# A change to a kernel

A Trainium2 kernel in raw Bass. Each change is traced through the code before it is run; then its result is given, and at the end why.

## The inputs

From the reference program:

~~~python
kernel_name = 'mk_sandwich_d1_jaxref_r4_64e541'
~~~

The reference program's inputs, by name, type and shape:

~~~text
L0_attn_x: float32 [2, 2048, 256]
L0_attn_Wq: float32 [256, 256]
L0_attn_Wk: float32 [256, 256]
L0_attn_Wv: float32 [256, 256]
L0_attn_Wo: float32 [256, 256]
L0_attn_q_norm_w: float32 [16]
L0_attn_k_norm_w: float32 [16]
L0_ffn_w1_w: float32 [1024, 256]
L0_ffn_w1_s: float32 [1024]
L0_ffn_w2_w: float32 [1024, 256]
L0_ffn_w2_s: float32 [1024]
L0_ffn_h1_w: float32 [1024, 1024]
L0_ffn_h1_s: float32 [1024]
L0_ffn_h2_w: float32 [1024, 1024]
L0_ffn_h2_s: float32 [1024]
L0_ffn_w3_w: float32 [256, 1024]
L0_ffn_w3_s: float32 [256]
~~~

## The kernel

This version passes the check below. Parts that the changes do not touch are left out, as marked.

~~~python
# ... lines 1 to 3 stand in the diff
from concourse import mybir
F32 = mybir.dt.float32
F32R = mybir.dt.float32r
I32 = mybir.dt.int32
ALU = mybir.AluOpType
ACT = mybir.ActivationFunctionType
AX = mybir.AxisListType
P = 128
B, T, D = 2, 2048, 256
H, HD = 16, 16
HID = 1024
NT = B * T // P
TPB = T // P
DC = D // P
HC = HID // P
QH = 4
NU = B * H // QH
QW = 512
NQT = T // QW
KPQ = QW // P
PARTS = 4 * HD
ROWS = PARTS + 1
PAIRS = QH // 2
STRIP = 32
LN_EPS = 1e-5
RMS_EPS = 1e-6
MASKED = -1e30
TG = 4
NG = NT // TG
MAX_SCORE = 40.0
W_CHUNK = 2048
# ... lines 35 to 44 stand in the diff
    def __init__(self, nc, start):
        self.nc, self.at = nc, start
    def __call__(self, name, shape, dt=F32):
        t = self.nc.alloc_sbuf_tensor_at(name, shape, dt, offset=self.at)
        self.at += -(-4 * int(np.prod(shape[1:])) // 32) * 32
        return t
def turn_of(u, i, buffers):
    return (u * NGR + i) % buffers
def at(it, per, n):
    return it * per + n
def wait(eng, sem, value):
    if not isinstance(value, int) or value > 0:
        eng.wait_ge(sem, value)
# ... lines 58 to 60 left out
class Chain:
    def __init__(self, eng, passed, sem, base=0):
        self.eng, self.passed, self.sem, self.base, self.n = eng, passed, sem, base, 0
    def add(self, ins):
        self.n += 1
        ins.then_inc(self.sem, 1)
    def join(self):
        wait_apart(self.eng, self.passed, self.sem, self.base + self.n)
# ... lines 69 to 73 left out
def peeled(eng, n, body):
    body(0, True, False)
    with eng.Fori(1, n - 1) as it:
        body(it, False, False)
    body(n - 1, False, True)
def score_banks():
    out = []
    for qt in reversed(range(NQT)):
        banks, k0 = [], KPQ * qt
        for h in range(QH):
            banks.append(([(k0, h, 0, 512, 0)], [0]))
        for h in range(QH):
            banks.append(([(k0 + 1, h, 128, 384, 0), (k0 + 3, h, 384, 128, 384)], [0, 384]))
        for h in range(2):
            banks.append(([(k0 + 2, h, 256, 256, 0), (k0 + 2, h + 2, 256, 256, 256)], [0, 256]))
        for kb in reversed(range(k0)):
            for h in range(QH):
# ... lines 91 to 122 stand in the diff
    qk_parts = dram("qk_parts", [2, 2, B, H * HD, T])
    v_all = dram("v_all", [NU, P, TPB, QH * STRIP])
    neg_max = dram("neg_max", [B * H, T])
    attn_t = dram("attn_t", [B, H * HD, T])
    with ExitStack() as top:
        g = Shared()
        g.ctx = top
        g.passed = top.enter_context(nc.semaphore("passed"))
        g.k_in = [top.enter_context(nc.semaphore(f"k_in{i}")) for i in range(NQT)]
        g.q_in = [top.enter_context(nc.semaphore(f"q_in{i}")) for i in range(NQT)]
        g.wo_in = top.enter_context(nc.semaphore("wo_in"))
        g.v_in = [top.enter_context(nc.semaphore(f"v_in{i}")) for i in range(NQT)]
        g.psum = top.enter_context(nc.psum_tensor("psum", [P, 8 * QW], F32))
        g.bank = [g.psum[:, i * QW:(i + 1) * QW] for i in range(8)]
        arena = Arena(nc, -(-nc.sbuf_base // 32) * 32)
        g.ident = arena("ident", [P, P])
# ... lines 139 to 150 left out
        work = Arena(nc, work_at)
        g.QT = work("QT", [P, PAIRS, T], F32R)
        g.KT = work("KT", [P, PAIRS, T], F32R)
        g.V = work("V", [P, TPB, QH, STRIP])
        o_at = work.at
        g.o_sb = [work(f"o_sb{i}", [P, QW]) for i in range(2)]
        g.den = work("den", [P, QW])
        g.o_norm = [work(f"o_norm{i}", [P, QW]) for i in range(2)]
# ... lines 159 to 165 stand in the diff
        g.gate = [dense(f"gate{i}", [P, QW]) for i in range(2)]
        g.at_in = dense("at_in", [P, DC, QW])
        assert dense.at == o_at
        g.y = dense("y", [P, TG, D])
        g.ob = dense("ob", [P, TG, D])
        g.S3 = dense("S3", [P, D])
        assert dense.at <= staged_at
        dense.at = staged_at
        g.x_in = dense("x_in", [P, TG, D])
        g.xf = dense("xf", [P, TG, D])
        assert dense.at == probs_at
        g.hb_s = dense("hb_s", [P, 2, HC, QW], F32R)
        g.xfT = dense("xfT", [P, DC, QW])
        assert dense.at == work.at
        g.Wo = dense("Wo", [P, DC, D])
        g.S = dense("S_scales", [P, 4, HC])
# ... lines 182 to 194 left out
        first = prep(nc, g, Arena(nc, weights_at), work_at, Arena(nc, probs_at), Arena(nc, work.at), x, wq, wk, wv, qw, kw, cos, sin,
                     qk_parts, v_all)
        heads = attention(nc, g, x, wo, wffn, w1s, w2s, h1s, h2s, qk_parts, v_all, attn_t, first)
        layers = ffn(nc, g, Arena(nc, weights_at), wffn, w3s, x, qk_parts, v_all, neg_max, attn_t, out, heads)
        with nc.Block() as block:
            @block.sync
            def _(sp):
# ... lines 202 to 206 left out
            def _(pool):
# ... lines 208 to 211 left out
            def _(act):
# ... lines 213 to 217 left out
            def _(pe):
# ... lines 219 to 222 left out
            def _(dve):
# ... lines 224 to 227 left out
def prep(nc, g, low, low_end, middle, high, x, wq, wk, wv, qw, kw, cos, sin, qk_parts, v_all):
    ident, passed, bank = g.ident, g.passed, g.bank
    ctx = g.ctx
    def sem(name):
        return ctx.enter_context(nc.semaphore(name + "_p"))
    hi = low("hi", [P, 2, 4, QW], F32R)
    lo = low("lo", [P, 2, 4, QW], F32R)
    X = middle("X", [P, NPIECE * TG, D])
# ... lines 236 to 249 left out
    S = high("S", [P, TPB, HD // 2])
# ... lines 251 to 263 left out
    p_tq = [bank[6 + i].rearrange("p (c t) -> p c t", t=P) for i in range(2)]
    x_in = [sem(f"x_in{i}") for i in range(NPIECE)]
# ... lines 266 to 279 left out
    xnT_ready = sem("xnT_ready")
# ... lines 281 to 291 left out
    lo_ready = sem("lo_ready")
# ... lines 293 to 297 left out
    def piece_of(it):
        return NQT - 1 - it % NQT
    def batch_of(it):
        return it // NQT
    xv = x.rearrange("(n j p) d -> n p j d", j=TG, p=P)
    def sync(sp):
        def load_x(it):
            sp.dma_start(X[:, it * TG:(it + 1) * TG, :], xv[batch_of(it) * NQT + piece_of(it)]).then_inc(x_in[it], 16)
# ... lines 306 to 314 stand in the diff
        def store_v(it):
            keys = slice(piece_of(it) * KPQ, (piece_of(it) + 1) * KPQ)
            units = slice(batch_of(it) * H // QH, (batch_of(it) + 1) * H // QH)
            sp.wait_ge(v_ready, at(it, TG, TG))
            sp.dma_start(v_all[units].rearrange("u p k e -> p u k e")[:, :, keys],
                         vst[it % 2][:]).then_inc(v_out[it % 2], 16)
        def store_parts(it):
            for part, (buf, ready) in enumerate(((hi, hi_ready), (lo, lo_ready))):
                sp.wait_ge(ready, at(it, TG, TG))
                for qk in range(2):
                    dst = qk_parts[part, qk, batch_of(it)].rearrange("(c p) t -> p c t", p=P)[
                        :, :, piece_of(it) * QW:(piece_of(it) + 1) * QW]
                    sp.dma_start(dst, buf[:, it % 2, 2 * qk:2 * qk + 2, :].bitcast(F32)).then_inc(parts_out[it % 2], 16)
        def load(it):
            sp.wait_ge(parts_out[it % 2], (it // 2 + 1) * 64)
            sp.wait_ge(v_out[it % 2], (it // 2 + 1) * 16)
            load_pair_piece(sp, qk_parts, g.QT, g.KT, 0, piece_of(it), g.q_in[piece_of(it)], g.k_in[piece_of(it)])
            load_v_piece(sp, v_all, g.V, 0, piece_of(it), g.v_in[piece_of(it)])
# ... lines 333 to 340 left out
    def gpsimd(pool):
        pool.memset(ident[:], 0.0).then_inc(ident_ready, 1)
# ... lines 343 to 346 left out
        pool.affine_select(out=ident[:], in_=ident[:], compare_op=ALU.not_equal, fill=1.0, base=0,
                           pattern=[[-1, P]], channel_multiplier=1).then_inc(ident_ready, 1)
        for buf in vst:
            pool.memset(buf[:], 1.0).then_inc(pads_ready, 1)
        for n in range(NTILE):
# ... lines 352 to 356 left out
            wait(pool, tq_ready, n - 1)
# ... lines 358 to 361 left out
    def put_hi(act, n):
        s, it, j = n % 2, n // TG, n % TG
        act.wait_ge(tq_ready, n + 1)
        wait(act, parts_out[it % 2], it // 2 * 64)
        nc.scalar.copy(hi[:, it % 2, :, j * P:(j + 1) * P], p_tq[s]).then_inc(hi_ready, 1)
# ... lines 367 to 418 left out
    def vector(dve):
        step = Chain(dve, passed, dve_step)
        def stats(n, i):
            nc.vector.bn_stats(g_stats[:, i, :], X[:, n * TG + i, :]).then_inc(stat_step, 1)
        def aggregate(n, i0=0, i1=TG):
            wait_apart(dve, passed, stat_step, 2 * n * TG + i0 + i1)
            for i in range(i0, i1):
                nc.vector.bn_aggr(g_mv[:, i, :], g_stats[:, i, :]).then_inc(stat_step, 1)
            wait_apart(dve, passed, stat_step, 2 * n * TG + 2 * i1)
            dve.nop().then_inc(var_ready, 1)
        def factors_of(n, i0, i1, count):
            dve.wait_ge(std_ready, count)
            nc.vector.reciprocal(norm[:, n, 0, i0:i1], g_std[:, i0:i1]).then_inc(rstd_ready, 1)
            wait_apart(dve, passed, rstd_ready, count)
# ... lines 433 to 435 left out
            wait_apart(dve, passed, norm_ready, count)
        def factors(n):
            factors_of(n, 0, TG, n + 2)
        def some_stats(n, i0, i1, landed):
            dve.wait_ge(landed, 16)
            for i in range(i0, i1):
                stats(n, i)
            aggregate(n, i0, i1)
# ... lines 444 to 466 left out
        def put_lo(n):
            s, it, j = n % 2, n // TG, n % TG
            dve.wait_ge(hi_ready, n + 1)
            wait(dve, parts_out[it % 2], it // 2 * 64)
            nc.vector.tensor_tensor(lo[:, it % 2, :, j * P:(j + 1) * P], p_tq[s],
                                    hi[:, it % 2, :, j * P:(j + 1) * P].bitcast(F32),
                                    ALU.subtract).then_inc(lo_ready, 1)
        for n in range(NTILE):
            s, it, j = n % 2, n // TG, n % TG
            if 0 < it < NPIECE - 2:
                if j == 0:
                    dve.wait_ge(x_in[it + 2], 16)
                if j < 2:
                    stats(it + 2, 2 * j)
                    stats(it + 2, 2 * j + 1)
                elif j == 2:
                    aggregate(it + 2)
                else:
# ... lines 485 to 492 stand in the diff
            dve.wait_ge(sq_ready, n + 1)
            wait(dve, rms_ready, n - 1)
            nc.vector.tensor_reduce(ms[:, s, :], sq[:, s, :].rearrange("p (g d) -> p g d", d=HD),
                                    AX.X, ALU.add).then_inc(ms_ready, 1)
            wait(dve, rc_ready, n - 1)
            rotate(nc, p_qk[s], ra[:, s, :], rb[:, s, :], T1[:, pos], T2[:, pos]).then_inc(rb_ready, 1)
            dve.wait_ge(rms_ready, n + 1)
            wait(dve, rd_ready, n - 1)
            nc.vector.reciprocal(ri[:, s, :], rms[:, s, :]).then_inc(ri_ready, 1)
            if n == 0:
                some_stats(1, 0, TG, x_in[1])
# ... lines 504 to 506 left out
        for n in (NTILE - 2, NTILE - 1):
# ... lines 508 to 510 left out
            nc.vector.tensor_copy(hi[:, it % 2, :, j * P:(j + 1) * P], p_tq[s]).then_inc(hi_ready, 1)
            put_lo(n)
    def turn_x(pe, n):
        s = n % 2
        pe.wait_ge(xn_ready, n + 1)
        wait(pe, xnT_ready, n - 1)
        for c in range(DC):
            ins = pe.transpose(p_tp[s][:, c, :], xn[:, s, c * P:(c + 1) * P], ident[:])
        ins.then_inc(xt_ready, 1)
    def turn_qk(pe, n):
        s = n % 2
        pe.wait_ge(rd_ready, n + 1)
        wait(pe, lo_ready, n - 1)
# ... lines 524 to 533 stand in the diff
            s = n % 2
            if 0 < n < NTILE - 1:
                turn_x(pe, n + 1)
            pe.wait_ge(xnT_ready, n + 1)
            wait(pe, rb_ready, n - 1)
            for c in range(DC):
                pe.matmul(p_qk[s], xnT[:, s, c, :], W[:, c, 0:2 * D], start=(c == 0), stop=(c == DC - 1))
            wait(pe, v_ready, n - 1)
            if n == 0:
                pe.wait_ge(w_in[1], 16)
            for c in range(DC):
# ... lines 545 to 550 stand in the diff
    parts = Shared()
    parts.sync, parts.gpsimd, parts.scalar, parts.vector, parts.tensor = sync, gpsimd, scalar, vector, tensor
    parts.turn_qk, parts.n = turn_qk, NTILE
    parts.v_ready, parts.xnT_ready, parts.rb_ready, parts.sq_ready, parts.lo_ready = (
        v_ready, xnT_ready, rb_ready, sq_ready, lo_ready)
    return parts
def rotate(nc, qk, ra, rb, t1, t2):
# ... lines 558 to 560 left out
    for a in range(2):
        ins = nc.vector.tensor_tensor(
            rb4[:, :, :, a * half:(a + 1) * half], qk4[:, :, :, (1 - a) * half:(2 - a) * half],
            t2[:, :, a * half:(a + 1) * half].unsqueeze(2).to_broadcast([P, 2, H, half]), ALU.mult)
    return ins
def load_v_piece(sp, v_all, V, u, piece, landed):
    keys = slice(piece * KPQ, (piece + 1) * KPQ)
    sp.dma_start(V[:, keys], v_all.rearrange("u p k (h e) -> u p k h e", e=STRIP)[u, :, keys]).then_inc(landed, 16)
def load_quad_piece(sp, qk_parts, QT, KT, u, piece, landed):
    b, quad = u // (H // QH), u % (H // QH)
    for side, rows in ((0, (0, 0, 1, 1)), (1, (0, 1, 0, 1))):
# ... lines 572 to 576 left out
def load_pair_piece(sp, qk_parts, QT, KT, u, piece, q_in, k_in):
    b, quad = u // (H // QH), u % (H // QH)
    for side, rows in ((1, (0, 1, 0, 1)), (0, (0, 0, 1, 1))):
        for half in range(2):
            for r, part in enumerate(rows):
# ... lines 582 to 585 left out
                sp.dma_start(dst, src).then_inc((q_in, k_in)[side], 16)
def load_shift(sp, neg_max, QT, u, piece, landed):
    src = neg_max.rearrange("(u o h) t -> u o h t", h=QH, o=1)[u, :, :, piece * QW:(piece + 1) * QW]
    sp.dma_start(QT[4 * HD:ROWS, :, piece * QW:(piece + 1) * QW].bitcast(F32), src).then_inc(landed, 16)
def unbounded_attention(nc, g, s_, qk_parts, v_all, neg_max, attn_t):
    ident, passed, ctx = g.ident, g.passed, g.ctx
    def sem(name):
        return ctx.enter_context(nc.semaphore(name + "_u"))
    QS = s_("QS", [P, QH, T], F32R)
    KS = s_("KS", [P, QH, T], F32R)
    V = s_("V_u", [P, TPB, QH, STRIP])
# ... lines 597 to 605 left out
    p_s = [g.psum[:, i * T:(i + 1) * T] for i in range(2)]
# ... lines 607 to 628 left out
    items = [(qt, kb, h, max(0, kb - KPQ * qt) * P) for qt in range(NQT)
             for kb in [*range(KPQ * qt, KPQ * (qt + 1)), *range(KPQ * qt)] for h in range(QH)]
    NI = len(items)
    cuts = [kb >= KPQ * qt for qt, kb, _, _ in items]
    NCUT = sum(cuts)
    ends = [max(n for n, item in enumerate(items) if item[0] == qt) for qt in range(NQT)]
# ... lines 635 to 689 left out
    def tensor(pe):
        with unbounded(pe):
            pe.wait_ge(consts_r, 2)
            pe.wait_ge(ones_ready, 1)
            with pe.Fori(0, NU) as u:
                pe.wait_ge(loaded, at(u, NLOAD, NLOAD))
                for n in range(NR):
                    h, qb = n // TPB, n % TPB
                    buf = p_s[n % 2]
# ... lines 699 to 712 left out
                for i, (qt, kb, h, q0) in enumerate(items):
# ... lines 714 to 721 left out
                    if kb == KPQ * qt and h == 0:
                        pe.wait_ge(raw_ready, at(u, NQT, qt + 1))
                    pe.matmul(p_out[h * STRIP:(h + 1) * STRIP, q0:QW], V[:, kb, h, :], prob[:, 0:w],
                              start=(kb == KPQ * qt), stop=(kb == (KPQ * qt - 1 if qt else 3)),
                              skip_group_check=True).then_inc(used, 1)
                pe.wait_ge(raw_ready, at(u, NQT, NQT + 1))
    def vector(dve):
        with unbounded(dve):
            dve.wait_ge(consts, 2)
            nc.vector.tensor_copy(future[:], future_f[:]).then_inc(consts_r, 1)
            nc.vector.tensor_copy(ident_r[:], ident[:]).then_inc(consts_r, 1)
            dve.nop().then_inc(mx_ready, 2)
            dve.nop().then_inc(raw_ready, 1)
            dve.nop().then_inc(fin_ready, 1)
            with dve.Fori(0, NU) as u:
# ... lines 737 to 742 left out
                nc.vector.tensor_scalar(neg[:], p_s[0][0:NR, 0:P], -1.0, None, ALU.mult).then_inc(neg_ready, 1)
                dve.wait_ge(neg_out, at(u, 16, 16))
                for qt in range(NQT):
                    dve.wait_ge(used, at(u, NI, ends[qt] + 1))
                    wait_apart(dve, passed, fin_ready, at(u, NQT, qt + 1))
                    nc.vector.tensor_copy(o_raw[:], p_out).then_inc(raw_ready, 1)
                    wait_apart(dve, passed, raw_ready, at(u, NQT, qt + 2))
                    nc.vector.stream_shuffle(o_den[:], o_raw[:], [HD] * STRIP).then_inc(den_ready, 1)
                    wait_apart(dve, passed, den_ready, at(u, NQT, qt + 1))
                    nc.vector.reciprocal(o_den[:], o_den[:]).then_inc(rden_ready, 1)
                    wait_apart(dve, passed, rden_ready, at(u, NQT, qt + 1))
                    dve.wait_ge(fin_out, at(u, NQT * QH * 16, (qt + 1) * QH * 16))
                    nc.vector.tensor_tensor(o_fin[:], o_raw[:], o_den[:], ALU.mult).then_inc(fin_ready, 1)
    parts = Shared()
    parts.sync, parts.gpsimd, parts.scalar, parts.tensor, parts.vector = sync, gpsimd, scalar, tensor, vector
    return parts
def attention(nc, g, x, wo, wffn, w1s, w2s, h1s, h2s, qk_parts, v_all, attn_t, prepared):
    QT, KT, V, q_in, k_in, v_in, passed, bank = g.QT, g.KT, g.V, g.q_in, g.k_in, g.v_in, g.passed, g.bank
    ctx = g.ctx
# ... lines 762 to 772 stand in the diff
    o_copied = sem("o_copied")
    den_ready = sem("den_ready")
    rden_ready = sem("rden_ready")
    o_ready = sem("o_ready")
    o_out = [sem(f"o_out{i}") for i in range(2)]
    NDMA = 8 * 16
    p_flag = p_o[1][0:1, 0:1]
    END = NU - 1
    s_in = sem("s_in")
    at_in = sem("at_in_0")
    x_in = sem("x_in_0")
# ... lines 784 to 797 left out
    def project_tile(pe, j):
# ... lines 799 to 804 left out
        for c in range(DC):
            ins = pe.matmul(y_0(j), g.at_0[:, c, j * P:(j + 1) * P], g.Wo[:, c, :], start=(c == 0), stop=(c == DC - 1))
        ins.then_inc(y_made, 1)
    def turn_pair(pe, b):
        pe.wait_ge(xf_ready, 2 * b + 2)
        if b == 0:
            pe.wait_ge(o_copied, at(END, NQT, 3))
        else:
            pe.wait_ge(xs_ready, 2)
        for j in (0, 1):
            for c in range(DC):
                col = (j * DC + c) * P
                ins = pe.transpose(p_o[0][:, col:col + P], g.xf[:, 2 * b + j, c * P:(c + 1) * P], g.ident[:])
        ins.then_inc(xt_ready, 1)
    def early(pe, i):
        if i == FLAG_AT:
            pe.wait_ge(o_copied, at(END, NQT, 2))
# ... lines 822 to 832 left out
    def mix_pair(dve, step, b):
        pair = slice(2 * b, 2 * b + 2)
# ... lines 835 to 858 left out
    def put_rstd(pool, k):
        b, n = k // 2, k % 2
        pair = slice(2 * b, 2 * b + 2)
# ... lines 862 to 864 left out
    def store_outputs(sp, u, i, load):
        piece = NQT - 1 - i
# ... lines 867 to 870 left out
        for h in range(QH):
            sp.dma_start(attn_t[b].rearrange("(q h d) t -> q h d t", h=QH, d=HD)[
                quad, h, :, piece * QW:(piece + 1) * QW],
                o_norm[i % 2][h * STRIP:h * STRIP + HD, :]).then_inc(o_out[i % 2], 16)
    def load_chunk(sp, chunk):
        sp.dma_start(staged[:], wffn[chunk]).then_inc(w_in, 16)
    def sync(sp):
        for s in range(2):
            sp.nop().then_inc(o_out[s], 64)
# ... lines 880 to 882 left out
        def load_qk(u, piece):
            wait_apart(sp, passed, scores_ready, at(u, NGR, LAST[piece] + 1))
# ... lines 885 to 887 left out
        def body(u, chunks, last):
            for i, piece in enumerate(reversed(range(NQT))):
                if not last:
                    load_qk(u, piece)
                store_o(u, i, not last)
                if i == 0 and chunks > 0:
                    load_weights(2 * u + 1)
                if i == NQT - 1 and chunks > 1:
                    load_weights(2 * u + 2)
        with sp.Fori(0, W_CHUNKS // 2) as u:
            body(u, 2, False)
        body(W_CHUNKS // 2, 0, False)
        assert W_CHUNKS // 2 == END - 2
        for s in range(2):
            sp.wait_ge(o_out[s], (NU // B * NQT // 2 + 1) * 64)
# ... lines 903 to 905 left out
        load_x(sp, g, x, 0, x_in)
        for i, w in enumerate((w1s, w2s, h1s, h2s)):
            sp.dma_start(g.S[:, i, :], w).then_inc(s_in, 16)
        body(END - 1, 0, False)
        for i in range(NQT - 1):
            store_o(END, i, False)
    def sync_end(sp):
        store_outputs(sp, END, NQT - 1, False)
# ... lines 914 to 1037 stand in the diff
            nc.vector.stream_shuffle(den[:], o_sb[i % 2][:], [HD] * STRIP).then_inc(den_ready, 1)
        def invert(u, i):
            dve.wait_ge(den_ready, at(u, NQT, i + 1))
            nc.vector.reciprocal(den[:], den[:]).then_inc(rden_ready, 1)
        def norm_o(u, i):
            dve.wait_ge(rden_ready, at(u, NQT, i + 1))
# ... lines 1044 to 1058 left out
        def body(u, chunks):
            for i in range(NQT):
                copy_o(u, i)
                spread_den(u, i)
                invert(u, i)
                norm_o(u, i)
                if i < chunks:
                    for quarter in range(4):
                        round_weights(2 * u + i, quarter)
# ... lines 1068 to 1072 left out
        nc.vector.tensor_reduce(g.worst[:], g.w_diff[:], AX.X, ALU.max).then_inc(worst_ready, 1)
        body(END - 1, 0)
        put_flag(dve)
        step = Chain(dve, passed, step_m)
# ... lines 1077 to 1097 left out
    parts.o_copied, parts.probs_used = o_copied, probs_used
# ... lines 1099 to 1105 left out
def project(pe, g, banks, y_made):
    for j in range(TG):
        for c in range(DC):
            ins = pe.matmul(banks[j // 2][:, (j % 2) * D:(j % 2 + 1) * D], g.at_in[:, c, j * P:(j + 1) * P],
                            g.Wo[:, c, :], start=(c == 0), stop=(c == DC - 1))
        ins.then_inc(y_made, 1)
def turn_xf(pe, g, banks, xt_ready):
    for j in range(TG):
        for c in range(DC):
            col = ((j % 2) * DC + c) * P
            ins = pe.transpose(banks[j // 2][:, col:col + P], g.xf[:, j, c * P:(c + 1) * P], g.ident[:])
# ... lines 1117 to 1135 left out
def ln_stats(nc, g, step, n, tile, var_ready, j0=0, j1=TG):
# ... lines 1137 to 1144 left out
def ln_apply(nc, g, step, n, tile, out, j0=0, j1=TG):
# ... lines 1146 to 1151 left out
def mix_again(nc, g, x, attn_t, banks, tag):
    passed = g.passed
    def sem(name):
        return g.ctx.enter_context(nc.semaphore(name + tag))
    at_in = sem("at_in")
    x_in = sem("x_in")
    split = sem("split")
    y_made = sem("y_made")
    step_m = sem("step")
# ... lines 1161 to 1180 left out
        step = Chain(dve, passed, step_m)
# ... lines 1182 to 1205 left out
def ffn(nc, g, low, wffn, w3s, x, qk_parts, v_all, neg_max, attn_t, out, heads):
    passed, S, S3, xfT, xs, x2 = g.passed, g.S, g.S3, g.xfT, g.xs, g.x2
    gate, y, ob, temp, ha, hb, ha_s, hb_s = g.gate, g.y, g.ob, g.temp, g.ha, g.hb, g.ha_s, g.hb_s
    N_TEMP = len(temp)
    if True:
        def sem(name):
            return g.ctx.enter_context(nc.semaphore(name + "_ffn"))
        NBK = 6
# ... lines 1214 to 1216 left out
        bank = g.bank[:NBK]
# ... lines 1218 to 1222 left out
        x_in = sem("x_in_f")
# ... lines 1224 to 1248 left out
        def weights(Wx):
            flat = Wx[:].rearrange("p q e -> p (q e)")
            cut, mats = 0, []
            for rows, cols in ((D, HID), (D, HID), (HID, D), (HID, HID), (HID, HID)):
                size = rows // P * cols
# ... lines 1254 to 1256 left out
        def meet(eng):
            eng.nop().then_inc(met, 1)
            eng.wait_ge(met, 5)
        def by_inputs(eng, program, *general):
            eng.wait_ge(heads.fine_ready, 1)
# ... lines 1262 to 1269 left out
        if True:
            def sync(sp):
                sp.nop().then_inc(out_done, 16)
                def store(turn):
                    sp.dma_start(ov[turn], ob[:]).then_inc(out_done, 16)
                def body(it, first, last):
                    if not last:
                        wait_apart(sp, passed, y_made, at(it, TG, TG))
                        load_at(sp, g, attn_t, (it + 2) % NG, at_in)
                    if not first:
                        wait_apart(sp, passed, ob_ready, it)
                        store(it - 1)
                    if not last:
                        wait_apart(sp, passed, step_m, at(it, MIX_STEPS, MIX_X2))
                        load_x(sp, g, x, (it + 2) % NG, x_in)
                        wait_apart(sp, passed, blocks_ready, it + 1)
                        place_blocks(sp, y[:].rearrange("p j d -> p (j d)"), xfT[:], xt_in)
                def end_heads(sp):
                    heads.sync_end(sp)
                    sp.dma_start(S3[:], w3s.partition_broadcast(P)).then_inc(s3_in, 16)
                def program(exact):
                    if not exact:
                        for i in range(W_CHUNKS):
# ... lines 1293 to 1299 stand in the diff
                    if exact:
                        end_heads(sp)
                    peeled(sp, NG, body)
                    for b in range(2):
                        pair = slice(2 * b, 2 * b + 2)
                        sp.wait_ge(ob_ready, NG + b)
                        sp.dma_start(ov[NG - 1, :, pair], ob[:, pair]).then_inc(out_done, 16)
# ... lines 1307 to 1309 left out
                    sp.wait_ge(x_in, NG * 16)
# ... lines 1311 to 1313 left out
            def tensor(pe):
# ... lines 1315 to 1324 left out
                def program(exact):
                    W1, W2, W3, H1, H2 = weights(g.Wr if exact else g.Wf)
                    order = [(p, c) for p in range(2) for c in range(HC - 1)] + [(0, HC - 1), (1, HC - 1)]
# ... lines 1328 to 1330 left out
                    def body(it, first, last):
                        n = 0
                        def use(width, steps, *more):
                            nonlocal n
                            products = (steps,) + more
                            cuts = [range(len(steps) - 2), range(len(steps) - 2, len(steps))] if more else [range(len(steps))]
                            for ks in cuts:
                                for u, product in enumerate(products):
                                    if ks.start == 0:
                                        wait_read(it, n + u - NBK)
                                    for k in ks:
# ... lines 1342 to 1344 left out
                                        ins = pe.matmul(bank[(n + u) % NBK][:, 0:width], w, m, start=(k == 0),
                                                        stop=(k == len(product) - 1))
                                    if ks.stop == len(product):
                                        ins.then_inc(pe_ready, 1)
                            n += len(products)
                        pe.wait_ge(xs_ready, at(it, 2 * DC, 2 * DC))
                        for m in range(HC):
                            for W in (W1, W2):
                                col = slice(m * P, (m + 1) * P)
# ... lines 1354 to 1362 left out
                        for layer, (W, src_s, src) in enumerate(((H1, ha_s, ha), (H2, hb_s, hb))):
# ... lines 1364 to 1366 left out
                            for m in range(HC):
                                col = slice(m * P, (m + 1) * P)
# ... lines 1369 to 1394 left out
                    def body(it, first, last):
                        for m in range(HC):
                            n = 2 * m
                            act.wait_ge(pe_ready, at(it, USES, n + 1))
                            act.wait_ge(h1_ready, at(it, HC, m + 1))
                            nc.scalar.activation(gate[m % 2][:], bank[n % NBK][:], ACT.Silu,
                                                 scale=S[:, 0, m:m + 1]).then_inc(gate_ready, 1)
                        if not first:
                            tail(it - 1)
                        if not last:
                            for k in range(2):
                                act.wait_ge(var_m, at(it, 2, k + 1))
                                nc.scalar.activation(g.sd[:, k], g.mv[:, k, :, 1], ACT.Sqrt).then_inc(std_m, 1)
                        for layer, whole_out in ((2, hb), (3, ha)):
                            for m in range(HC):
                                n = layer * HC + m
                                k = (layer - 1) * HC + m
                                act.wait_ge(pe_ready, at(it, USES, n + 1))
                                if exact:
                                    act.wait_ge(parts_ready, at(it, NPARTS, 2 * k + 2))
                                dst = temp[k % N_TEMP][:] if exact else whole_out[:, m, :]
                                nc.scalar.activation(dst, bank[n % NBK][:], ACT.Gelu,
                                                     scale=S[:, layer, m:m + 1]).then_inc(h23_ready, 1)
# ... lines 1418 to 1572 left out
~~~

## The check

Each version is built for the chip and then run in the instruction-level simulator with its race detector on. The run must end, and the outputs must be finite and agree with the reference within bounds. A version can fail by a data race, a semaphore race, a deadlock, NaN or inf, wrong values, a read of memory that it has not written, or a refusal by the build. The simulator fills memory that was never written with NaN and refuses most reads of bytes that still belong to an earlier tile. The race detector takes semaphore waits and drains, with what follows from them, as order. Queue order serves between TensorE's matmuls and transposes, except in the row-tile case below; on another engine it does not order a compute instruction's write after an earlier compute instruction's read, whatever the distance. It also counts as data races, when nothing orders them, two engines on one PSUM bank and 32-partition quadrant, reads included; two matmuls from different row tiles of one tiling mode into one bank and quadrant; and two Pool instructions in which different Q7 cores both read or both write the same 16 partitions, the cores being counted from each operand's start partition. A wait on an engine's compute instruction covers its earlier compute instructions. Most reads of SBUF or PSUM bytes last written under another tensor's name are refused, padding included.

## Change 1, to the kernel above

~~~diff
--- before.py
+++ after.py
@@ -1,3 +1,4 @@
+import itertools
 from contextlib import ExitStack
 import numpy as np
 import concourse.bass as bass
@@ -35,10 +36,10 @@
 W_CHUNKS = (2 * D * HID + 2 * HID * HID + HID * D) // P // W_CHUNK
 WSTEPS = 12
 NPIECE = B * NQT
-FLAG_AT = 6
-PROJECT_AT = (12, 14, 22, 24)
-TURN_AT = (38, 48)
-WARM = 24
+FLAG_AT = 5
+PROJECT_AT = (9, 11, 15, 16)
+TURN_AT = (25, 30)
+WARM = 26
 class Shared:
     pass
 class Arena:
@@ -91,32 +92,74 @@
                 banks.append(([(kb, h, 0, 512, 0)], []))
         out.append((qt, banks))
     return out
+def score_pairs():
+    out = []
+    for qt, banks in score_banks():
+        banks = [[item + (item[0] >= KPQ * qt,) for item in items] for items, _ in banks]
+        out += [(qt, banks[i:i + 2]) for i in range(0, len(banks), 2)]
+    return out
+def half_of(items, second):
+    out = []
+    for kb, h, q0, w, c, tri in items:
+        c0, c1 = max(c, second * QW // 2), min(c + w, (second + 1) * QW // 2)
+        if c0 < c1:
+            out.append((kb, h, q0 + c0 - c, c1 - c0, c0 - second * QW // 2, tri and c0 == c))
+    return out
+PAIRS_OF_BANKS = score_pairs()
+NTRIPLE = 22
 def score_groups():
+    def placed(p, items, col):
+        return [(p, (kb, h, q0, w, col + c, tri)) for kb, h, q0, w, c, tri in items]
+    def begins(p):
+        qt, (first, _) = PAIRS_OF_BANKS[p]
+        return first[0][0] == KPQ * qt
     groups = []
-    for qt, banks in score_banks():
-        assert len(banks) % 2 == 0
-        for i in range(0, len(banks), 2):
-            groups.append((qt, banks[i:i + 2], i == len(banks) - 2))
+    for t in range(NTRIPLE):
+        three = range(3 * t, 3 * t + 3)
+        cut = [p for p in (3 * t + 1, 3 * t + 2) if not begins(p)][0]
+        _, (low, high) = PAIRS_OF_BANKS[cut]
+        for second, p in enumerate(p for p in three if p != cut):
+            _, (first, last) = PAIRS_OF_BANKS[p]
+            groups.append((3, [placed(p, first, 0) + placed(cut, half_of(low, second), 3 * QW // 2),
+                               placed(cut, half_of(high, second), QW) + placed(p, last, 2 * QW)]))
+    for p in range(3 * NTRIPLE, len(PAIRS_OF_BANKS)):
+        _, (first, last) = PAIRS_OF_BANKS[p]
+        groups.append((2, [placed(p, first, 0), placed(p, last, QW)]))
     return groups
-def in_turn(banks):
-    out = []
-    for k in range(2):
-        for n, (items, _) in enumerate(banks):
-            out += [(n, item) for item in items[k:k + 1]]
+def in_step(queues):
+    queues, work, out = [list(q) for q in queues], [0] * len(queues), []
+    while any(queues):
+        n = min((work[n], n) for n in range(len(queues)) if queues[n])[1]
+        work[n] += queues[n][0][1][3]
+        out.append(queues[n].pop(0))
     return out
-GROUPS = score_groups()
+def value_units():
+    units = []
+    for qt in reversed(range(NQT)):
+        mine = [p for p, pair in enumerate(PAIRS_OF_BANKS) if pair[0] == qt]
+        cuts = [mine[0:2], mine[2:4], mine[4:5]] + [mine[p:p + 2] for p in range(5, len(mine), 2)]
+        units += [(qt, cut, n == 0, n == len(cuts) - 1) for n, cut in enumerate(cuts)]
+    return units
+GROUPS = [(size, in_step(rows)) for size, rows in score_groups()]
+UNITS = value_units()
 NGR = len(GROUPS)
-NPB = 9
-NSB = 3
-LAG = 4
-assert NGR % 2 == 0
-HAS_TRI = [any(tri for _, tri in banks) for _, banks, _ in GROUPS]
+NUN = len(UNITS)
+NPB = 6
+NSB = 2
+LAG = 2
+assert NGR % 2 == 0 and NPB % 2 == 0
+PIECES = [[(i, (n, item)) for i, (_, products) in enumerate(GROUPS) for n, item in products if n in cut]
+          for _, cut, _, _ in UNITS]
+UNIT_GROUP = [max(i for i, _ in pieces) for pieces in PIECES]
+GROUP_UNIT = [max(k for k, pieces in enumerate(PIECES) if any(i == n for n, _ in pieces)) for i in range(NGR)]
+HAS_TRI = [any(item[5] for _, item in products) for _, products in GROUPS]
 NMASK = sum(HAS_TRI)
-FIRST = {}
-for _i, (_qt, _banks, _) in enumerate(GROUPS):
-    for _items, _ in _banks:
-        FIRST.setdefault(_items[0][0] // KPQ, _i)
-LAST = {qt: i for i, (qt, _, ends) in enumerate(GROUPS) if ends}
+IN_GROUP = [({PAIRS_OF_BANKS[p][0] for p, _ in products}, {item[0] // KPQ for _, item in products})
+            for _, products in GROUPS]
+FIRST = {piece: min(i for i in range(NGR) if piece in IN_GROUP[i][1]) for piece in range(NQT)}
+QFIRST = {qt: min(i for i in range(NGR) if qt in IN_GROUP[i][0]) for qt in range(NQT)}
+LAST = {qt: max(i for i in range(NGR) if qt in IN_GROUP[i][0]) for qt in range(NQT)}
+LAST_UNIT = {qt: max(k for k, unit in enumerate(UNITS) if unit[0] == qt) for qt in range(NQT)}
 def build(nc, x, wq, wk, wv, wo, qw, kw, cos, sin, wffn, w1s, w2s, h1s, h2s, w3s, out):
     def dram(name, shape):
         return nc.dram_tensor(name, shape, F32, kind="Internal").ap()
@@ -159,7 +202,7 @@
         staged_at = work.at
         g.staged = work("staged", [P, W_CHUNK])
         probs_at = work.at
-        g.probs = [work(f"probs{i}", [P, 2 * QW]) for i in range(NPB)]
+        g.probs = [work(f"probs{i}", [P, 3 * QW]) for i in range(NPB)]
         dense = Arena(nc, work_at)
         ha_at = dense.at
         g.ha_s = dense("ha_s", [P, 2, HC, QW], F32R)
@@ -306,9 +349,9 @@
         def load_w(j, w):
             sp.dma_start(W[:, :, j * D:(j + 1) * D], w.rearrange("(c p) n -> p c n", p=P)).then_inc(w_in[j // 2], 16)
         sp.dma_start(X[:, 0:1], xv[piece_of(0), :, 0:1]).then_inc(x_first, 16)
-        sp.dma_start(X[:, 1:TG], xv[piece_of(0), :, 1:TG]).then_inc(x_in[0], 16)
         load_w(0, wq)
         load_w(1, wk)
+        sp.dma_start(X[:, 1:TG], xv[piece_of(0), :, 1:TG]).then_inc(x_in[0], 16)
         load_w(2, wv)
         for it in range(1, NPIECE):
             load_x(it)
@@ -485,8 +528,13 @@
                     factors(it + 2)
             if n == 1:
                 factors(1)
+                dve.wait_ge(x_in[2], 16)
+                stats(2, 0)
+                stats(2, 1)
             if n == 2:
-                some_stats(2, 0, TG, x_in[2])
+                stats(2, 2)
+                stats(2, 3)
+                aggregate(2)
             if n == 3:
                 factors(2)
             pos = piece_of(it) * TG + j
@@ -524,10 +572,12 @@
         for c in range(4):
             ins = pe.transpose(p_tq[s][:, c, :], rd[:, s, c * P:(c + 1) * P], ident[:])
         ins.then_inc(tq_ready, 1)
+    def warm_up(pe, times):
+        for _ in range(times):
+            pe.transpose(p_tq[1][:, 0, :], ident[:], ident[:])
     def tensor(pe):
         pe.wait_ge(ident_ready, 2)
-        for _ in range(WARM):
-            pe.transpose(p_tq[1][:, 0, :], ident[:], ident[:])
+        warm_up(pe, WARM)
         turn_x(pe, 0)
         pe.wait_ge(w_in[0], 32)
         for n in range(NTILE):
@@ -545,6 +595,7 @@
                 ins = pe.matmul(p_v[s], xnT[:, s, c, :], W[:, c, 2 * D:3 * D], start=(c == 0), stop=(c == DC - 1))
             ins.then_inc(qkv_ready, 1)
             if n == 0:
+                warm_up(pe, 8)
                 turn_x(pe, 1)
             if n >= 2:
                 turn_qk(pe, n - 2)
@@ -762,11 +813,12 @@
     def sem(name):
         return ctx.enter_context(nc.semaphore(name))
     o_sb, den, o_norm, staged, probs = g.o_sb, g.den, g.o_norm, g.staged, g.probs
-    p_s = [g.psum[:, 2 * QW * i:2 * QW * (i + 1)] for i in range(NSB)]
+    p_s = [g.psum[:, 3 * QW * i:3 * QW * (i + 1)] for i in range(NSB)]
     p_o = [bank[6], bank[7]]
     w_in = sem("w_staged")
     w_step = sem("w_step")
     scores_ready = sem("scores_ready")
+    half_ready = sem("half_ready")
     probs_ready = sem("probs_ready")
     masked = sem("masked")
     probs_used = sem("probs_used")
@@ -914,124 +966,133 @@
         for s in range(2):
             sp.wait_ge(o_out[s], (NU * NQT // 2 + 1) * 64)
     def gpsimd(pool):
-        def mask(buf, kinds):
-            b0 = 0
-            while b0 < len(kinds):
-                tri, m = kinds[b0], b0 + 1
-                if len(tri) == 1:
-                    while m < len(kinds) and kinds[m] == tri:
-                        m += 1
-                    v = buf[:, b0 * QW:m * QW].rearrange("p (n c) -> p n c", c=QW)[:, :, 0:P]
-                elif tri:
-                    v = buf[:, b0 * QW:m * QW].rearrange("p (a c) -> p a c", c=P)[
-                        :, 0:tri[1] // P + 1:tri[1] // P, :]
-                if tri:
-                    ins = nc.gpsimd.affine_select(out=v, in_=v, compare_op=ALU.is_ge, fill=0.0, base=0,
-                                                  pattern=[[0, v.shape[1]], [1, P]],
-                                                  channel_multiplier=-1)
-                b0 = m
+        def mask(buf, windows):
+            windows = sorted(windows)
+            while windows:
+                run = windows[:1]
+                for w in windows[1:]:
+                    even = list(itertools.takewhile(windows.__contains__, itertools.count(windows[0], w - windows[0])))
+                    run = max(run, even, key=len)
+                step = run[1] - run[0] if len(run) > 1 else P
+                v = buf.rearrange("p (n c) -> p n c", c=P)[:, run[0] // P:run[-1] // P + 1:step // P, :]
+                ins = nc.gpsimd.affine_select(out=v, in_=v, compare_op=ALU.is_ge, fill=0.0, base=0,
+                                              pattern=[[0, v.shape[1]], [1, P]], channel_multiplier=-1)
+                windows = [w for w in windows if w not in run]
             return ins
         def put_mask(u, i):
             wait_apart(pool, passed, probs_ready, at(u, NGR, i + 1 + NSB))
-            mask(probs[turn_of(u, i, NPB)], [tuple(tri) for _, tri in GROUPS[i][1]]).then_inc(masked, 1)
+            mask(probs[turn_of(u, i, NPB)], [item[4] for _, item in GROUPS[i][1] if item[5]]).then_inc(masked, 1)
         MASKS = [i for i in range(NGR) if HAS_TRI[i]]
         pool.memset(g.ones[:], 1.0).then_inc(ones_ready, 1)
         for u in range(END):
             for i in MASKS:
                 put_mask(u, i)
         for i in MASKS:
-            if i > LAST[NQT - 1] and i == min(k for k in MASKS if k > LAST[NQT - 1]):
+            if i == QFIRST[NQT - 2]:
                 for k in range(4):
                     put_rstd(pool, k)
             put_mask(END, i)
     def scalar(act):
         nc.scalar.activation(g.warm[:], g.ident[:, 0:1], ACT.Exp)
         act.nop().then_inc(probs_ready, NSB)
+        def units_of(n):
+            return n // NGR * NUN + GROUP_UNIT[n % NGR] + 1 if n >= 0 else 0
         def body(u):
-            for i, (qt, banks, ends) in enumerate(GROUPS):
-                n = len(banks) * QW
+            for i, (size, _) in enumerate(GROUPS):
+                n = size * QW
                 act.wait_ge(scores_ready, at(u, NGR, i + 1))
-                act.wait_ge(probs_used, at(u, NGR, i + 1))
+                wait(act, probs_used, units_of(u * NGR + i - NPB))
                 nc.scalar.activation(probs[turn_of(u, i, NPB)][:, 0:n], p_s[turn_of(u, i, NSB)][:, 0:n],
                                      ACT.Exp).then_inc(probs_ready, 1)
         for u in range(NU):
             body(u)
     def tensor(pe):
-        pe.nop().then_inc(probs_used, NPB)
         def scores(u, i):
-            qt, banks, _ = GROUPS[i]
             for piece in range(NQT):
                 if i == FIRST[piece]:
                     pe.wait_ge(k_in[piece], at(u, NDMA, NDMA))
-            if i == 0 or GROUPS[i - 1][0] != qt:
-                pe.wait_ge(q_in[qt], at(u, NDMA, NDMA))
+            for qt in range(NQT):
+                if i == QFIRST[qt]:
+                    pe.wait_ge(q_in[qt], at(u, NDMA, NDMA))
             pe.wait_ge(probs_ready, at(u, NGR, i + 1))
-            for n, (kb, h, q0, w, c) in in_turn(banks):
+            size, products = GROUPS[i]
+            middle = [(p, item) for p, item in products if size == 3 and item[4] // QW == 1]
+            uppers = sum(item[1] % 2 for _, item in middle)
+            assert all(item[1] % 2 for _, item in middle[:uppers])
+            for p, (kb, h, q0, w, c, tri) in products:
+                qt = PAIRS_OF_BANKS[p][0]
                 rows = slice((h % 2) * PARTS, (h % 2 + 1) * PARTS)
-                ins = pe.matmul(p_s[turn_of(u, i, NSB)][:, n * QW + c:n * QW + c + w],
+                k = middle.index((p, (kb, h, q0, w, c, tri))) if (p, (kb, h, q0, w, c, tri)) in middle else None
+                if k is not None and k == uppers:
+                    pe.wait_ge(half_ready, at(u, 2 * NTRIPLE, i + 1))
+                ins = pe.matmul(p_s[turn_of(u, i, NSB)][:, c:c + w],
                                 KT[rows, h // 2, kb * P:(kb + 1) * P],
                                 QT[rows, h // 2, qt * QW + q0:qt * QW + q0 + w],
                                 start=True, stop=True)
+                if k is not None and k == uppers - 1:
+                    ins.then_inc(half_ready, 1)
             ins.then_inc(scores_ready, 1)
-        def values(u, i, last=False):
-            qt, banks, ends = GROUPS[i]
+        def values(u, unit):
+            qt, cut, begins, _ = UNITS[unit]
             order = NQT - 1 - qt
-            if i == 0 or GROUPS[i - 1][0] != qt:
+            i = UNIT_GROUP[unit]
+            if begins:
                 pe.wait_ge(o_copied, at(u, NQT, order + 1))
-                if last and order == 1:
+                if u == 0 and unit == 0:
+                    pe.wait_ge(prepared.lo_ready, prepared.n)
+                if u == END and order == 1:
                     pe.wait_ge(y_used, 2)
-                if last and order == 2:
+                if u == END and order == 2:
                     pe.wait_ge(xs_ready, 4)
             if qt == NQT - 1:
-                piece = min(kb for items, _ in banks for kb, *_ in items) // KPQ
+                piece = min(item[0] for _, (_, item) in PIECES[unit]) // KPQ
                 pe.wait_ge(v_in[piece], at(u, 16, 16))
             pe.wait_ge(probs_ready, at(u, NGR, i + 1 + NSB))
-            if HAS_TRI[i]:
-                pe.wait_ge(masked, at(u, NMASK, sum(HAS_TRI[:i + 1])))
-            for n, (items, _) in enumerate(banks):
-                for kb, h, q0, w, c in items:
-                    ins = pe.matmul(p_o[order % 2][h * STRIP:(h + 1) * STRIP, q0:q0 + w],
-                                    V[:, kb, h, :], probs[turn_of(u, i, NPB)][:, n * QW + c:n * QW + c + w],
-                                    start=(kb == KPQ * qt), stop=(kb == (0 if qt else 3)),
-                                    skip_group_check=True)
+            cuts = [group for group, (_, item) in PIECES[unit] if item[5]]
+            if cuts:
+                pe.wait_ge(masked, at(u, NMASK, sum(HAS_TRI[:max(cuts) + 1])))
+            for group, (kb, h, q0, w, c, _) in by_heads(unit):
+                ins = pe.matmul(p_o[order % 2][h * STRIP:(h + 1) * STRIP, q0:q0 + w],
+                                V[:, kb, h, :], probs[turn_of(u, group, NPB)][:, c:c + w],
+                                start=(kb == KPQ * qt), stop=(kb == (0 if qt else 3)),
+                                skip_group_check=True)
             ins.then_inc(probs_used, 1)
-        def body(u, first, last):
-            for i in range(0, NGR, 2):
-                for k in range(i, i + 2):
-                    if k + NSB < NGR:
-                        scores(u, k + NSB)
-                    elif not last:
-                        scores(u + 1, k + NSB - NGR)
-                if first and i == 0:
+        def by_heads(unit):
+            heads_ = [[(group, item) for group, (_, item) in PIECES[unit] if item[1] == h] for h in range(QH)]
+            return in_step(heads_)
+        def body(u):
+            for i in range(NGR):
+                if i + NSB < NGR:
+                    scores(u, i + NSB)
+                elif u < END:
+                    scores(u + 1, i + NSB - NGR)
+                if u == 0 and i == 0:
                     prepared.turn_qk(pe, prepared.n - 1)
-                if first and i == LAG:
-                    pe.wait_ge(prepared.lo_ready, prepared.n)
-                if last:
+                if u == END:
                     early(pe, i)
-                for k in range(i, i + 2):
-                    if k >= LAG:
-                        values(u, k - LAG, last)
-                    elif not first:
-                        values(u - 1, NGR + k - LAG)
+                for v, unit in due(u * NGR + i):
+                    values(v, unit)
+        def due(step):
+            return [(u, k) for u in range(NU) for k, i in enumerate(UNIT_GROUP) if u * NGR + i + LAG == step]
         pe.wait_ge(prepared.v_ready, prepared.n)
+        pe.wait_ge(prepared.xnT_ready, prepared.n)
         scores(0, 0)
-        pe.wait_ge(prepared.xnT_ready, prepared.n)
-        scores(0, 1)
         prepared.turn_qk(pe, prepared.n - 2)
         pe.wait_ge(prepared.rb_ready, prepared.n)
         pe.wait_ge(prepared.sq_ready, prepared.n)
-        scores(0, 2)
-        assert NSB == 3
+        scores(0, 1)
+        assert NSB == 2
         for u in range(NU):
-            body(u, u == 0, u == NU - 1)
-        for i in range(LAG):
-            values(NU - 1, NGR - LAG + i, True)
+            body(u)
+        for step in range(NU * NGR, NU * NGR + LAG):
+            for u, unit in due(step):
+                values(u, unit)
         pe.wait_ge(probs_ready, NU * NGR + NSB)
     def vector(dve):
         dve.nop().then_inc(o_copied, 2)
         dve.nop().then_inc(w_step, WSTEPS)
         def copy_o(u, i):
-            dve.wait_ge(probs_used, at(u, NGR, LAST[NQT - 1 - i] + 1 + NPB))
+            dve.wait_ge(probs_used, at(u, NUN, LAST_UNIT[NQT - 1 - i] + 1))
             nc.vector.tensor_copy(o_sb[i % 2][:], p_o[i % 2]).then_inc(o_copied, 1)
         def spread_den(u, i):
             wait_apart(dve, passed, o_copied, at(u, NQT, i + 1 + 2))
@@ -1293,7 +1354,7 @@
                             sp.dma_start(g.Wf[:, i, :], wffn[i]).then_inc(w_in, 16)
                         sp.wait_ge(w_in, W_CHUNKS * 16)
                     else:
-                        sp.wait_ge(heads.probs_used, NU * NGR + NPB)
+                        sp.wait_ge(heads.probs_used, NU * NUN)
                         sp.wait_ge(heads.xf_ready, TG)
                     load_at(sp, g, attn_t, 1, at_in)
                     load_x(sp, g, x, 1, x_in)
~~~

### Trace

1. Hunks in order:
 - `itertools` is imported; `FLAG_AT`, `PROJECT_AT`, `TURN_AT`, `WARM` change.
 - Score banks become triples: two pairs of banks plus half of a third pair, with `UNITS` for the value products. `NPB` 9→6, `NSB` 3→2, `LAG` 4→2.
 - `probs` becomes 6 buffers of 3*QW.
 - Prep: the X DMA moves behind wq and wk, stats of piece 2 are split over n=1 and n=2, and 8 warm-up transposes go into bank 7.
 - `p_s` becomes 2 slots of 3 banks; `half_ready` is new.
 - The mask, exp, scores, values, start-up order and `copy_o` counts are rewritten, and the ffn wait on `probs_used` becomes NU*NUN.

2. Counts. Banks per qt are 10+16qt, so 58, 42, 26, 10: 136 banks, 68 pairs, starting at pairs 0, 29, 50, 63. 22 triples take 66 pairs and give 44 groups of size 3; pairs 66 and 67 give 2 of size 2. NGR=46 is even. Units are 15+11+7+3=36=NUN. `probs` is 6*6144=36864 bytes, the same as 9*4096, so the dense assertions on `work.at` still hold (32768+4096).

3. Does a cut ever halve a starting product? The value `start` clears the whole bank and quadrant, so a halved kb=k0 would lose the first half. Starting pairs are 0,1; 29,30; 50,51; 63,64. t=0 cuts 2 (1 begins); t=9 (27,28,29) cuts 28; t=10 cuts 31; t=16 cuts 49; t=17 cuts 52; t=21 (63,64,65) cuts 65. None is a starting pair. Each qt's first unit is its two starting pairs, so all four heads start at full width before any accumulation.

4. Columns. `half_of` of (k0+1,128,384,0),(k0+3,384,128,384) gives 256 columns, then 128+128. Low halves go to 768..1023, high halves to 512..767, so slot banks 0, 1, 2 are all filled. `tri and c0 == c` keeps the triangle only where the item starts. The exp over 1536 columns therefore reads no unwritten column.

5. Row tiles. Low banks hold even heads and high banks odd ones, `h % 2` choosing 64 rows; the k0+2 banks pair h with h+2, the same parity. Bank 0 is all even, bank 2 all odd, and bank 1 mixes them. Is that a conflict between row tiles? The Trainium skill's PSUM page says two row tiles must not write one bank and quadrant at once. In `in_step` the even queue first spends 512 columns on `first`, the odd queue begins with its 256 middle columns. With 512: work (512,0), the odd half goes next. With 384+128: (384,0), then odd. With 256+256 a tie picks even, leading to 512 against at most 256 of odd. The uppers always precede any lower, and there is at least one of each. The last upper does `then_inc(half_ready, 1)`, the first lower waits at(u,44,i+1): 1 for group 0, 44 for group 43, 45 for u=1 group 0. That closes it.

6. Score slots. `scores` waits `probs_ready` u*46+i+1; two initial counts mean exps 0..i-2 are done, so the slot is free. The odd writes of a size-2 group in bank 1 follow that wait too. Slot 0 is banks 0–2, slot 1 banks 3–5, values use 6 and 7.

7. Prob buffers. The exp of n waits `units_of(n-6)`, the last unit that uses that group. Unit completions are counted in order if UNIT_GROUP is monotone: pair 3t ends in group 2t, the other two in 2t+1, hence monotone. A unit's partner pair can push its last group to g+2, issued at step g+4. Exp g+6 is needed by scores(g+8) at step g+6, after that. No cycle. Every triangle lies in a unit that waits `masked` through `max(cuts)`, so `probs_used` also orders the Pool write before the overwrite.

8. Mask operand. Windows are multiples of 128 in a buffer of 12 blocks; the loop takes equal-step runs and removes them. `buf.rearrange` acts on the tensor itself where the old code sliced first; it still splits 1536 into 12 blocks of 128, and the printed code has no refusal for it. The mask's Pool writes start at partition 0 throughout, so there cores keep their partitions.

9. Loads. LAST covers the later half of a cut pair (LAST[3]=19), so Q and K are overwritten after both halves. FIRST and QFIRST wait for data at the first mixed group, QFIRST[2]=19. In qt=3 every unit after the diagonal ones has one kb, so waiting for the single V piece suffices.

10. Start-up. Group 0 now needs bank 2 as well, and slot 1 waits for bank 3. Both come after `xnT_ready`, and slot 1 also after `rb_ready` and `sq_ready`. The exact prep banks stand in left-out lines, but all four signals are waited at least as early as each wider slot requires under the old order. Exp 0 writes over X; scores(0,0) after `xnT_ready` means every tile has been transposed. Unit 0 is due at step 3, after `turn_qk(pe, prepared.n - 1)` at step 0, and waits `lo_ready` before bank 6.

11. Prep DVE. Stats for piece 2 total 20 `stat_step` counts before aggregation: 16 plus 4, matching 2*2*4+0+4. `aggregate(1)` has finished reading `g_stats` with its closing wait at n=0. The 8 transposes write bank 7 at n=0, while the first read of that bank follows `turn_qk` of tile 1 at n=3; PE order and `tq_ready` cover it.

12. Last unit. The flag at step 5 follows END-1's final units (due 0 and 1) and waits the copy. Projects at 9 to 16 precede order 1, due 22, which waits `y_used`. `put_rstd` sits before mask 19, a group that does hold triangles, first needed at step 22. qt=3 ends at step 21; turns at 25 and 30 follow it and precede order 2 at 36, which waits `xs_ready` 4. Does Pool block PE before the projects? Only masks of group 19 onward come later, so no.

13. Totals. `copy_o` drops NPB together with the removed initial increment; ffn waits 8*36=288, the number of units issued, including those at the two trailing steps.

14. Forecast: the riskiest access is the two row tiles sharing each slot's middle bank, closed by `pe.wait_ge(half_ready, at(u, 2 * NTRIPLE, i + 1))`. The remaining doubt is in left-out bank and arena lines. A pass is expected.

Verdict before the run: it passes the check (chance of passing: 83 in 100).

### Result

The version passed the check. It also gave the right result on a Trainium2 chip.

## Why change 1 passed

A near version failed with a data race:

~~~text
PsumBankConflict: PSUM bank conflict (core 0): PE WRITE(psum) and the earlier PE WRITE(psum) both use PSUM bank 1, partitions 0-31, and nothing orders them: the earlier instruction is PE instruction #348 and engine PE is only synchronized with PE instructions through #346. PSUM collision: two Tensor Engine matmuls from different row tiles (stationary operands at SBUF partitions 64 and 0, tiling mode 64x128) write the same PSUM bank quadrant (partitions 0-127 and 0-127) without ordering. The PE array runs different row tiles of one tiling mode concurrently; on trn2 this is NRT error 1004 (PSUM_COLLISION) at 4 or more fp32 columns per matmul and silently wrong sums at 1-2 columns.
[cut]
~~~

From that version to this one (the hunks that bear on the fault; one other is left out):

~~~diff
--- before.py
+++ after.py
@@ -814,4 +819,5 @@
     w_step = sem("w_step")
     scores_ready = sem("scores_ready")
+    half_ready = sem("half_ready")
     probs_ready = sem("probs_ready")
     masked = sem("masked")
@@ -1010,11 +1016,20 @@
                     pe.wait_ge(q_in[qt], at(u, NDMA, NDMA))
             pe.wait_ge(probs_ready, at(u, NGR, i + 1))
-            for p, (kb, h, q0, w, c, _) in GROUPS[i][1]:
+            size, products = GROUPS[i]
+            middle = [(p, item) for p, item in products if size == 3 and item[4] // QW == 1]
+            uppers = sum(item[1] % 2 for _, item in middle)
+            assert all(item[1] % 2 for _, item in middle[:uppers])
+            for p, (kb, h, q0, w, c, tri) in products:
                 qt = PAIRS_OF_BANKS[p][0]
                 rows = slice((h % 2) * PARTS, (h % 2 + 1) * PARTS)
+                k = middle.index((p, (kb, h, q0, w, c, tri))) if (p, (kb, h, q0, w, c, tri)) in middle else None
+                if k is not None and k == uppers:
+                    pe.wait_ge(half_ready, at(u, 2 * NTRIPLE, i + 1))
                 ins = pe.matmul(p_s[turn_of(u, i, NSB)][:, c:c + w],
                                 KT[rows, h // 2, kb * P:(kb + 1) * P],
                                 QT[rows, h // 2, qt * QW + q0:qt * QW + q0 + w],
                                 start=True, stop=True)
+                if k is not None and k == uppers - 1:
+                    ins.then_inc(half_ready, 1)
             ins.then_inc(scores_ready, 1)
         def values(u, unit):
~~~

The place most easily broken is the middle bank of each three-bank score slot. `rows = slice((h % 2) * PARTS, (h % 2 + 1) * PARTS)` puts even heads on row tile 0 and odd heads on row tile 64. Bank 0 of a slot takes only even heads and bank 2 only odd ones, but bank 1 takes the cut pair's high half (odd) and low half (even).

The rule comes from the check, the message and the Trainium skill's PSUM page: matmuls from different row tiles of one tiling mode may not write one bank and quadrant unordered, and TensorE queue order does not serve there.

The last odd product carries `ins.then_inc(half_ready, 1)`; the first even one is preceded by `pe.wait_ge(half_ready, at(u, 2 * NTRIPLE, i + 1))`. The assertion checks that all odd middle products come first. There is one increment per triple group, 44 per turn, so the target i+1 is exact.

The near version had neither line. Its message names bank 1 and stationary operands at SBUF partitions 64 and 0, with PE synchronized only through #346 while #348 was the earlier write. That fits an odd and an even half in slot 0's middle bank, likely in the first group; the message does not name the group.

The trace in hindsight. The forecast was right, and step 5 decided it: it found the two row tiles in the middle bank and closed them with the `half_ready` increment and wait, counted 1, 44 and 45. Recounted and holding: 136 banks, 68 pairs, 46 groups, 36 units, `LAST[3]` = 19, orders 1 and 2 due at steps 22 and 36, 20 `stat_step` counts, and 288 for `probs_used`. Step 1 misdescribes the grouping: in `score_groups` a three-bank group holds one pair of banks and half of the cut pair, not two pairs and a half, so three pairs give two groups, as step 2 counts. Step 10 rested on left-out bank assignments of prep, and parts of step 12 on the left-out `early` lines; step 8 left the builder's acceptance of `buf.rearrange` open. The passing run settles these for the check, and the correct chip result stands beside it.

To carry over. When score products are repacked so that heads from different row tiles share a PSUM bank, check for a semaphore increment on the last product of one row tile and a wait before the first of the other, and recount both per group and per loop turn.
